# A change to a kernel

A Trainium2 kernel in raw Bass for eight cores. Each change is traced through the code before it is run; then its result is given, and at the end why.

## The inputs

From the reference program:

~~~python
kernel_name = 'mk_recurrent_d1_jaxref_4096_7d2f2f'
def setup_inputs(seed: int = 0):
    np.random.seed(seed)
    _w = jnp.asarray
    def _L0_attn_setup():
        import jax, jax.numpy as jnp
        import numpy as np
        B, T, H, S, F, G = (2, 2048, 4096, 1024, 9984, 6)
        GRAD_ORDER_MIN = 4
        THD = 2.5
        key = jax.random.key(seed)
        ks = jax.random.split(key, 9)
        sc = 0.02
        hidden_states = jax.random.normal(ks[0], (B, T, H), jnp.float32)
        up_w = jax.random.normal(ks[1], (S, H), jnp.float32) * sc
        gate_w = jax.random.normal(ks[2], (S, H), jnp.float32) / np.sqrt(H)
        local_point = jax.random.normal(ks[3], (S,), jnp.float32)
        local_approx_output = jax.random.normal(ks[4], (H, S), jnp.float32) * sc
        fuse_weight = jax.random.normal(ks[5], (H, S, G), jnp.float32) * sc
        discount_factor = jnp.asarray(np.cumsum(np.log(np.arange(1, G + 1, dtype=np.float64))), jnp.float32)
        ffn_gate_w = jax.random.normal(ks[6], (F, H), jnp.float32) * sc
        ffn_up_w = jax.random.normal(ks[7], (F, H), jnp.float32) * sc
        ffn_down_w = jax.random.normal(ks[8], (H, F), jnp.float32) * sc
        return {'hidden_states': hidden_states, 'up_w': up_w, 'gate_w': gate_w, 'local_point': local_point, 'local_approx_output': local_approx_output, 'fuse_weight': fuse_weight, 'discount_factor': discount_factor, 'ffn_gate_w': ffn_gate_w, 'ffn_up_w': ffn_up_w, 'ffn_down_w': ffn_down_w}
    _L0_attn_in = _L0_attn_setup()
    def _L0_ffn_setup():
        import jax, jax.numpy as jnp
        import numpy as np
        MAX_THRESHOLD = 1.0 / 8.0
        SCALING = 32.0 / 16.0
        key = jax.random.key(seed)
        ks = jax.random.split(key, 8)
        B_, S, D, O, E, R = (4, 2048, 4096, 4096, 8, 16)
        sd = 1.0 / np.sqrt(D)
        return {'x': jax.random.normal(ks[0], (B_, S, D), jnp.float32), 'W_base': jax.random.normal(ks[1], (O, D), jnp.float32) * sd, 'b_base': jax.random.normal(ks[2], (O,), jnp.float32) * 0.01, 'W_gate': jax.random.normal(ks[3], (E, D), jnp.float32) * sd, 'W_thr': jax.random.normal(ks[4], (1, D), jnp.float32) * sd, 'b_thr': jax.random.normal(ks[5], (1,), jnp.float32) * 0.01, 'A': jax.random.normal(ks[6], (E, R, D), jnp.float32) * sd, 'B': jax.random.normal(ks[7], (O,), jnp.float32)[None, :, None] * jnp.zeros((E, O, R), jnp.float32) + jax.random.normal(jax.random.fold_in(key, 7), (E, O, R), jnp.float32) * (1.0 / np.sqrt(R))}
    _L0_ffn_in = _L0_ffn_setup()
    _d = {
        "L0_attn_hidden_states": _L0_attn_in["hidden_states"],
        "L0_attn_up_w": _L0_attn_in["up_w"],
        "L0_attn_gate_w": _L0_attn_in["gate_w"],
        "L0_attn_local_point": _L0_attn_in["local_point"],
        "L0_attn_local_approx_output": _L0_attn_in["local_approx_output"],
        "L0_attn_fuse_weight": _L0_attn_in["fuse_weight"],
        "L0_attn_discount_factor": _L0_attn_in["discount_factor"],
        "L0_attn_ffn_gate_w": _L0_attn_in["ffn_gate_w"],
        "L0_attn_ffn_up_w": _L0_attn_in["ffn_up_w"],
        "L0_attn_ffn_down_w": _L0_attn_in["ffn_down_w"],
        "L0_ffn_W_base": _L0_ffn_in["W_base"],
        "L0_ffn_b_base": _L0_ffn_in["b_base"],
        "L0_ffn_W_gate": _L0_ffn_in["W_gate"],
        "L0_ffn_W_thr": _L0_ffn_in["W_thr"],
        "L0_ffn_b_thr": _L0_ffn_in["b_thr"],
        "L0_ffn_A": _L0_ffn_in["A"],
        "L0_ffn_B": _L0_ffn_in["B"],
    }
    _x0 = _d["L0_attn_hidden_states"]
    _d["L0_attn_hidden_states"] = jax.random.normal(jax.random.fold_in(jax.random.key(seed), 1), (4, 4096, 4096), dtype=_x0.dtype)
    del _x0
    return _d
~~~

## The kernel

This version passes the check below. Parts that the changes do not touch are left out, as marked.

~~~python
from contextlib import ExitStack
import numpy as np
import concourse.bass as bass
import concourse.mybir as mybir
from concourse.bass_utils import run_bass_kernel_spmd
F32 = mybir.dt.float32
BF16 = mybir.dt.bfloat16
AF = mybir.ActivationFunctionType
ALU = mybir.AluOpType
AX = mybir.AxisListType
NCORE = 8
H = 4096
EPS = 1e-5
UP = 103
U_MOE = 8
U_D = 9
U_G = 87
NU = 2 * UP
NE = 128
KP = 67
PH = ((0, 17), (17, 17), (34, 17), (51, 16))
PROD_BLK = (0, 1, 2, 3, 4, 5, 6)
DBLK = 8192
EBLK = 8704
BXW = 60928
RAWW = 8704
SW = 2176
X11, W22, Y21, Z12 = 0, 1, 2, 3
SEMS = ("CST", "MST", "MSI", "BTB", "RW0", "RW1", "SQ", "ST", "LA", "LV", "NX", "BS",
        "PR", "SU", "DL", "TP", "AB", "CB", "TS", "KT0", "KT1",
        "HL", "MT", "GT", "MV", "MA", "WT", "WH",
        "K4", "K1", "V3", "F0", "F2", "E1", "C1", "C2", "YR", "ZR", "XR", "WR",
        "GC", "GM", "DC", "DM", "SC", "SM", "OC", "OM", "LC", "LM", "FC", "FM", "PF")
def is8(U):
    return U < NU and U % UP < U_D
def pr(U, p):
    if U < NU:
        tp, u = divmod(U, UP)
        return tp * 730 + (8 * u if u <= U_D else 72 + 7 * (u - U_D)) + p + 1
    return 1460 + 7 * (U - NU) + p + 1
def su(U, i):
    return 5 * (so(U) - 1) + i + 1
def so(U):
    if U < NU:
        tp, u = divmod(U, UP)
        return tp * 94 + u - U_D + 1
    return 188 + U - NU + 1
def rw(U):
    return 16 * (U // 2 + 1)
def npair(U):
    return 16 if U < NU else PH[(U - NU) // 16 % 4][1]
def e_of(U):
    e = U - NU
    return e // 64, e // 16 % 4, e % 16
def final(U):
    return U >= NU and e_of(U)[1] == 3
def fo(U):
    tp, _, h = e_of(U)
    return tp * 16 + h + 1
def tpn(tp, sc, i):
    return 7 * (tp * 4 + sc) + i + 1
def cb(tp, sc, op, i):
    return 2 * (tp * 28 + sc * 7 + op) + i + 1
def kt_b(tp, sc, op):
    return tp * 67 + sc * 7 + op
def kt_d(tp, i):
    return tp * 67 + 28 + i
def stored(kt):
    return 16 * (kt // 2 + 1)
def nx(tp, j):
    return 2 * (tp * 16 + j + 1)
def s_done(tp, kp, h):
    return 16 * (tp * 16 + h + 1) if kp == 0 else 16 * (tp * 32 + (kp - 1) * 16 + h + 1)
def build():
    nc = bass.Bass("TRN2", target_bir_lowering=False)
    EI = dict(kind="ExternalInput")
    x_q = nc.dram_tensor("x_q", [2, 4, 128, 8192], F32, **EI)
    wx = nc.dram_tensor("wx", [UP, 128, 8192], F32, **EI)
    we = nc.dram_tensor("we", [16, 128, KP * 512], F32, **EI)
    btb = nc.dram_tensor("btb", [128, H], F32, **EI)
    cstd = nc.dram_tensor("cstd", [128, 16], F32, **EI)
    mstd = nc.dram_tensor("mstd", [128, 164], F32, **EI)
    indd = nc.dram_tensor("indd", [8, 128], F32, **EI)
    out_d = nc.dram_tensor("out", [2, 16, 128, 2048], F32, kind="ExternalOutput")
    kd = nc.dram_tensor("kd", [2, 4, 7, 128, EBLK], BF16, kind="Internal")
    g_d = nc.dram_tensor("g_d", [2, 16, 128, 2048], F32, kind="Internal")
    s_d = nc.dram_tensor("s_d", [2, 16, 128, 2048], F32, kind="Internal")
    bx = nc.alloc_sbuf_tensor("bx", [128, BXW], BF16)
    raw = nc.alloc_sbuf_tensor("raw", [128, 2 * RAWW], BF16)
    sums = nc.alloc_sbuf_tensor("sums", [128, 5 * SW], BF16)
    misc = nc.alloc_sbuf_tensor("misc", [128, 8464], F32)
    miscb = misc.bitcast(BF16)
    P0 = nc.alloc_psum_tensor("P0", [128, 2048], F32)
    P1 = nc.alloc_psum_tensor("P1", [128, 2048], F32)
    def f(a, n):
        return misc[:, a:a + n]
    def quads(buf0, q, n=1):
        return misc[:, buf0 + q * 512:buf0 + (q + n) * 512]
    CST = 8448
    neglp, eps_c, c_bc = 0, 8, 9
    TILE0 = 2 * 6656
    CROSS0 = 2 * 6144
    DEL, PP, QQ = 0, 2048, 4096
    VA, VB = f(0, 512), f(512, 512)
    SG = 2048
    LG, HH = 1024, 4096
    WTB = miscb[0:8, 2048:3072]
    SMALL = 1536
    WHB = 2 * 5120
    MST = 5632
    GTB = 2048
    STG, SLD, GLD = 1024, 3072, 5120
    ones = sums[:, 2048:2176]
    ident = f(MST, 128)
    ind = miscb[0:8, 2 * (MST + 164):2 * (MST + 164) + 128]
    sq = [miscb[:, k * 1024:(k + 1) * 1024] for k in range(4)]
    l_mean, l_var, l_r = f(2048, 1024), f(3072, 1024), f(5120, 1024)
    m_bf = miscb[:, 8192:9216]
    def cst(c):
        return misc[:, CST + c:CST + c + 1]
    def bias_g(c):
        return misc[:, MST + 128 + c:MST + 129 + c]
    def tile(par, b, n=1):
        if par:
            return bx[:, 57344 + b * 512:57344 + (b + n) * 512]
        return miscb[:, TILE0 + b * 512:TILE0 + (b + n) * 512]
    def tile3(par):
        if par:
            return bass.AP(bx, 57344, [[BXW, 128], [512, 7], [1, 512]])
        return bass.AP(miscb, TILE0, [[16928, 128], [512, 7], [1, 512]])
    def cross(par, q):
        if par:
            return raw[:, q * RAWW + 8192:q * RAWW + 8704]
        return miscb[:, CROSS0 + q * 512:CROSS0 + (q + 1) * 512]
    def cross2(par):
        if par:
            return bass.AP(raw, 8192, [[2 * RAWW, 128], [RAWW, 2], [1, 512]])
        return bass.AP(miscb, CROSS0, [[16928, 128], [512, 2], [1, 512]])
    def two(ap):
        return ap.rearrange("p (a b) -> p a b", a=2)
    def wq(U, q, j):
        o = (U % 2) * RAWW + j * 512 + q * 128
        return raw[:, o:o + 128]
    def wqs(U, q):
        n = npair(U)
        return bass.AP(raw, (U % 2) * RAWW + q * 128, [[2 * RAWW, 128], [512, n], [1, 128]])
    def sm(i, j):
        return sums[:, i * SW + j * 128:i * SW + (j + 1) * 128]
    def sms(i, n):
        return bass.AP(sums, i * SW, [[5 * SW, 128], [128, n], [1, 128]])
    def blk(U, b, j):
        o = b * (DBLK if U < NU else EBLK) + j * 512
        return bx[:, o:o + 512]
    def bxs(b, nb, j, nj):
        return bass.AP(bx, b * DBLK + j * 512, [[BXW, 128], [DBLK, nb], [1, nj * 512]])
    with ExitStack() as ctx:
        sem = {name: ctx.enter_context(nc.semaphore(name)) for name in SEMS}
        XL = [ctx.enter_context(nc.semaphore(f"XL{d}")) for d in range(16)]
        BL = [ctx.enter_context(nc.semaphore(f"BL{b}")) for b in range(7)]
        RW = (sem["RW0"], sem["RW1"])
        KT = (sem["KT0"], sem["KT1"])
        block = ctx.enter_context(nc.Block())
        @block.sync
        def _(sync):
            def store_tile(kt, tp, k):
                sync.wait_ge(sem["TS"], kt + 1)
                sync.dma_start(
                    out=kd[tp, k // 17, :, :, (k % 17) * 512:(k % 17) * 512 + 512].rearrange("b p c -> p b c"),
                    in_=tile3(kt % 2)).then_inc(KT[kt % 2], 16)
            def load_phase(ph, b):
                U = NU + 16 * ph
                sync.wait_ge(sem["PR"], pr(U - 1, b if ph else min(b + 1, 6)))
                if ph == 0 and b == 0:
                    sync.wait_ge(KT[0], stored(132))
                    sync.wait_ge(KT[1], stored(133))
                n = PH[ph % 4][1] * 512
                sync.dma_start(out=bx[:, b * EBLK:b * EBLK + n],
                               in_=kd[ph // 4, ph % 4, b, :, 0:n]).then_inc(BL[b], 16)
            def load_sg(U, part):
                tp, _, h = e_of(U)
                c = 1024 if part == "C" else 0
                sync.wait_ge(sem["S" + part], s_done(tp, 2, h))
                if fo(U) > 1:
                    sync.wait_ge(sem["F" + part], fo(U) - 1)
                sync.dma_start(out=f(SLD + c, 1024), in_=s_d[tp, h, :, c:c + 1024]).then_inc(sem["L" + part], 16)
                sync.dma_start(out=f(GLD + c, 1024), in_=g_d[tp, h, :, c:c + 1024]).then_inc(sem["L" + part], 16)
            sync.dma_start(out=f(CST, 16), in_=cstd[:, :]).then_inc(sem["CST"], 16)
            for tp in range(2):
                for sc in range(4):
                    for op in range(7):
                        store_tile(kt_b(tp, sc, op), tp, op * 4 + sc)
                sync.wait_ge(sem["TP"], tpn(tp, 3, 6))
                sync.wait_ge(sem["CB"], cb(tp, 3, 6, 1))
                sync.dma_start(out=f(MST, 164), in_=mstd[:, :]).then_inc(sem["MST"], 16)
                for i in range(39):
                    if tp == 0 and 2 <= i < 34:
                        tq, j = divmod(i - 2, 16)
                        sync.dma_start(
                            out=out_d[tq, j, :, :].rearrange("p (q c) -> p q c", q=4),
                            in_=x_q[tq, :, :, j * 512:(j + 1) * 512].rearrange("q p c -> p q c")
                        ).then_inc(sem["PF"], 16)
                    store_tile(kt_d(tp, i), tp, 28 + i)
                for j in range(16):
                    U = tp * UP + U_G + j
                    sync.wait_ge(sem["YR"], so(U))
                    sync.wait_ge(sem["ZR"], so(U))
                    sync.dma_start(out=g_d[tp, j, :, 1024:2048], in_=f(GTB + 1024, 1024)).then_inc(sem["GC"], 16)
                    sync.wait_ge(sem["XR"], so(U))
                    sync.wait_ge(sem["WR"], so(U))
                    sync.dma_start(out=g_d[tp, j, :, 0:1024], in_=f(GTB, 1024)).then_inc(sem["GM"], 16)
            for b in range(7):
                load_phase(0, b)
            sync.wait_ge(sem["GC"], 512)
            sync.wait_ge(sem["GM"], 512)
            for e in range(NE):
                U = NU + e
                tp, kp, h = e_of(U)
                last = h == 15 and e + 1 < NE
                nxt = e + 1 < NE and final(U + 1)
                if nxt:
                    load_sg(U + 1, "C")
                if last:
                    for b in range(5):
                        load_phase(e // 16 + 1, b)
                if kp == 0:
                    sync.wait_ge(sem["YR"], so(U))
                    sync.wait_ge(sem["ZR"], so(U))
                    sync.dma_start(out=s_d[tp, h, :, 1024:2048], in_=f(STG + 1024, 1024)).then_inc(sem["DC"], 16)
                if last:
                    for b in range(5, 7):
                        load_phase(e // 16 + 1, b)
                if nxt:
                    load_sg(U + 1, "M")
                if kp == 0:
                    sync.wait_ge(sem["C1"], so(U))
                    sync.wait_ge(sem["C2"], so(U))
                    sync.dma_start(out=s_d[tp, h, :, 0:1024], in_=f(STG, 1024)).then_inc(sem["DM"], 16)
        @block.gpsimd
        def _(gpsimd):
            def load_w(U):
                if U >= NU + NE:
                    return
                if U >= 2:
                    if is8(U - 2):
                        gpsimd.wait_ge(sem["PR"], pr(U - 2, 7))
                    else:
                        gpsimd.wait_ge(sem["PR"], pr(U - 2, 1))
                        gpsimd.wait_ge(sem["SU"], su(U - 2, 4))
                if U < NU:
                    src, n = wx[U % UP, :, :], 8192
                else:
                    tp, kp, h = e_of(U)
                    src, n = we[h, :, PH[kp][0] * 512:(PH[kp][0] + PH[kp][1]) * 512], PH[kp][1] * 512
                o = (U % 2) * RAWW
                gpsimd.dma_start(out=raw[:, o:o + n], in_=src).then_inc(RW[U % 2], 16)
            def load_x(tp, d):
                q, g = 2 * (d // 8) + d % 2, d % 8 // 2
                if tp:
                    gpsimd.wait_ge(sem["PR"], pr(UP - 1, 6 if q >= 2 else 4))
                o = (3 + q) * DBLK + g * 2048
                gpsimd.dma_start(out=bx[:, o:o + 2048],
                                 in_=x_q[tp, q, :, g * 2048:(g + 1) * 2048]).then_inc(XL[d], 16)
            for tp in range(2):
# ... lines 264 to 268 left out
                for u in range(UP):
                    U = tp * UP + u
                    load_w(U + 2)
                    if u == U_D:
                        gpsimd.wait_ge(sem["MST"], 16 * (tp + 1))
                        gpsimd.dma_start(out=ind, in_=indd[:, :]).then_inc(sem["MSI"], 16)
                    if u == U_D + 40:
                        gpsimd.wait_ge(sem["WH"], 2 * (tp + 1))
                        gpsimd.dma_start(out=miscb[:, 2048:4096], in_=btb[:, 0:2048]).then_inc(sem["BTB"], 16)
                        gpsimd.dma_start(out=miscb[:, 8192:10240], in_=btb[:, 2048:4096]).then_inc(sem["BTB"], 16)
                if tp == 0:
                    for d in range(16):
                        load_x(1, d)
            gpsimd.wait_ge(sem["PF"], 512)
            for e in range(NE):
                U = NU + e
                tp, kp, h = e_of(U)
                load_w(U + 2)
                if kp == 1 or kp == 2:
                    gpsimd.wait_ge(sem["YR"], so(U))
                    gpsimd.wait_ge(sem["ZR"], so(U))
                    name = "DC" if kp == 1 else "SC"
                    gpsimd.wait_ge(sem[name], s_done(tp, kp - 1, h))
                    gpsimd.dma_start(out=s_d[tp, h, :, 1024:2048], in_=f(STG + 1024, 1024),
                                     accum_op=ALU.add).then_inc(sem["SC"], 16)
                    gpsimd.wait_ge(sem["C1"], so(U))
                    gpsimd.wait_ge(sem["C2"], so(U))
                    name = "DM" if kp == 1 else "SM"
                    gpsimd.wait_ge(sem[name], s_done(tp, kp - 1, h))
                    gpsimd.dma_start(out=s_d[tp, h, :, 0:1024], in_=f(STG, 1024),
                                     accum_op=ALU.add).then_inc(sem["SM"], 16)
                if kp == 3:
                    gpsimd.wait_ge(sem["FC"], fo(U))
                    gpsimd.dma_start(out=out_d[tp, h, :, 1024:2048], in_=f(STG + 1024, 1024),
                                     accum_op=ALU.add).then_inc(sem["OC"], 16)
                    gpsimd.wait_ge(sem["FM"], fo(U))
                    gpsimd.dma_start(out=out_d[tp, h, :, 0:1024], in_=f(STG, 1024),
                                     accum_op=ALU.add).then_inc(sem["OM"], 16)
            gpsimd.wait_ge(sem["OC"], 512)
            gpsimd.wait_ge(sem["OM"], 512)
        @block.tensor
        def _(tensor):
            def bank(P, q):
                return P[:, q * 512:(q + 1) * 512]
            def product(U, P, q, lhs, b, start):
                n = npair(U)
                if U >= NU and (U - NU) % 16 == 0:
                    tensor.wait_ge(BL[b], 16 * ((U - NU) // 16 + 1))
                for j in range(n):
                    mm = tensor.matmul(bank(P, q), lhs(j), blk(U, b, j), start=start and j == 0,
                                       stop=j == n - 1, skip_group_check=not start)
                mm.then_inc(sem["PR"], 1)
            def seven(U):
                n = so(U)
                tensor.wait_ge(RW[U % 2], rw(U))
                if n > 1:
                    tensor.wait_ge(sem["YR"], n - 1)
                product(U, P0, Y21, lambda j: wq(U, 3, j), 0, True)
                if n > 1:
                    tensor.wait_ge(sem["ZR"], n - 1)
                product(U, P0, Z12, lambda j: wq(U, 0, j), 1, True)
                tensor.wait_ge(sem["SU"], su(U, 0))
                if n > 1:
# ... lines 332 to 334 left out
                tensor.wait_ge(sem["K4"], n)
                product(U, P0, Y21, lambda j: sm(1, j), 3, False)
                tensor.wait_ge(sem["SU"], su(U, 2))
                tensor.wait_ge(sem["V3"], n)
                product(U, P0, Z12, lambda j: sm(2, j), 4, False)
                if U < NU and U % UP >= U_G:
                    g_adds(U, n)
                tensor.wait_ge(sem["SU"], su(U, 3))
                if U < NU and U % UP == U_D:
                    tensor.wait_ge(sem["BS"], 16 * (U // UP + 1))
                tensor.wait_ge(sem["K1"], n)
                product(U, P0, X11, lambda j: sm(3, j), 5, False)
                moe = U < NU and U % UP >= U_G
                if moe:
                    j, tp = U % UP - U_G, U // UP
                    tensor.wait_ge(sem["E1"], n)
                    tensor.matmul(bank(P0, Z12), btile(j), whq(1), start=False, stop=True,
                                  skip_group_check=True)
                tensor.wait_ge(sem["SU"], su(U, 4))
# ... lines 354 to 358 left out
            def btile(c):
                o = 2048 + c * 128 if c < 16 else 8192 + (c - 16) * 128
                return miscb[:, o:o + 128]
            def whq(t):
                return miscb[:, WHB + t * 512:WHB + (t + 1) * 512]
            def g_adds(U, n):
                j, tp = U % UP - U_G, U // UP
                tensor.wait_ge(sem["BTB"], 32 * (tp + 1))
                tensor.wait_ge(sem["F2"], n)
                tensor.matmul(bank(P0, Y21), btile(j + 16), whq(0), start=False, stop=True,
                              skip_group_check=True)
                tensor.wait_ge(sem["K1"], n)
                tensor.matmul(bank(P0, X11), btile(j), whq(0), start=False, stop=True,
                              skip_group_check=True)
            def eight(U, P, by_pair):
                steps = ((X11, 0, 3), (Z12, 0, 6), (Y21, 2, 3), (W22, 2, 6),
                         (X11, 1, 5), (Z12, 1, 4), (Y21, 3, 5), (W22, 3, 4))
                tensor.wait_ge(RW[U % 2], rw(U))
                if by_pair:
                    for j in range(16):
                        tensor.wait_ge(sem["NX"], nx(U // UP, j))
                        for p, (q, w, b) in enumerate(steps):
                            mm = tensor.matmul(bank(P, q), wq(U, w, j), blk(U, b, j), start=p < 4 and j == 0,
                                               stop=p >= 4 and j == 15)
                            if j == 15:
                                mm.then_inc(sem["PR"], 1)
# ... lines 385 to 387 left out
            for tp in range(2):
# ... lines 389 to 405 left out
                for sc in range(4):
                    U = tp * UP + 2 * sc
# ... lines 408 to 422 left out
                for u in range(U_D, U_G):
                    seven(tp * UP + u)
                    if u == U_D + 3:
                        tensor.wait_ge(sem["HL"], 4 * (tp + 1))
                        tensor.wait_ge(sem["MST"], 16 * (tp + 1))
                        for t in range(8):
                            mm = tensor.transpose(P1[:, t * 12:t * 12 + 9],
                                                  misc[0:9, LG + t * 128:LG + (t + 1) * 128], ident[0:9, 0:9])
                        mm.then_inc(sem["MT"], 1)
                    if u == U_D + 5:
# ... lines 433 to 450 left out
        def _(vector):
            def bank(P, q, n=1):
                return P[:, q * 512:(q + n) * 512]
            def wsum(U, i):
                if U >= NU + NE:
                    return
                n = npair(U)
                if i == 0:
                    vector.wait_ge(RW[U % 2], rw(U))
                a, b, op = ((0, 3, ALU.add), (2, 3, ALU.add), (0, 1, ALU.add),
                            (1, 3, ALU.subtract), (2, 0, ALU.subtract))[i]
                if not is8(U - 1):
                    vector.wait_ge(sem["PR"], pr(U - 1, 2 + i))
                vector.tensor_tensor(sms(i, n), wqs(U, a), wqs(U, b), op).then_inc(sem["SU"], 1)
            def tile_sums(kt):
                par = kt % 2
                vector.tensor_tensor(two(tile(par, 0, 2)), cross2(par), two(tile(par, 3, 2)), ALU.subtract)
                vector.tensor_tensor(tile(par, 2), tile(par, 3), tile(par, 4), ALU.add)
                vector.tensor_tensor(tile(par, 5), cross(par, 0), tile(par, 4), ALU.add)
                vector.tensor_tensor(tile(par, 6), cross(par, 1), tile(par, 3), ALU.add).then_inc(sem["TS"], 1)
            def power_sums(tp, sc, op):
                vector.wait_ge(sem["CB"], cb(tp, sc, op, 1))
                tile_sums(kt_b(tp, sc, op))
            def powers(tp, sc):
                d, P, Q = f(DEL, 2048), f(PP, 2048), f(QQ, 2048)
                U = tp * UP + 2 * sc
# ... lines 477 to 507 left out
            def sgq(q, n=1):
                return quads(SG, q, n)
            def seven(U):
                n, fin = so(U), final(U)
                down = U >= NU
                up = (not down) and U_D <= U % UP < U_G and (U % UP - U_D) % 2 == 1
                ahead = U + 1 if U + 1 != UP else NU + NE
                kt = kt_d(U // UP, (U % UP - U_D) // 2) if up else 0
                par = kt % 2
                vector.wait_ge(sem["PR"], pr(U, 1))
                vector.wait_ge(sem["K4"], n)
                vector.tensor_tensor(VA, bank(P0, Z12), VA, ALU.add).then_inc(sem["V3"], 1)
                wsum(ahead, 0)
                vector.wait_ge(sem["V3"], n)
                vector.wait_ge(sem["K1"], n)
                vector.tensor_tensor(VB, VB, VA, ALU.add).then_inc(sem["F0"], 1)
                vector.wait_ge(sem["PR"], pr(U, 3))
                vector.wait_ge(sem["F0"], n)
                vector.tensor_tensor(VB, VB, bank(P0, Y21), ALU.subtract).then_inc(sem["F2"], 1)
                if up:
                    vector.wait_ge(sem["YR"], n - 1)
                    vector.tensor_tensor(cross(par, 0), bank(P0, Y21), sgq(2), ALU.mult).then_inc(sem["YR"], 1)
                if fin:
                    vector.wait_ge(sem["LC"], 32 * fo(U))
                    if fo(U) % 16 == 1:
                        vector.wait_ge(sem["SC"], s_done(e_of(U)[0], 2, 15))
                    else:
                        vector.wait_ge(sem["OC"], 16 * (fo(U) - 1))
                    vector.tensor_tensor(quads(STG, 2), bank(P0, Y21), quads(SLD, 2), ALU.add).then_inc(sem["YR"], 1)
                wsum(ahead, 1)
                vector.wait_ge(sem["PR"], pr(U, 4))
                vector.tensor_tensor(VA, VA, bank(P0, Z12), ALU.subtract).then_inc(sem["E1"], 1)
                if up:
                    vector.wait_ge(sem["ZR"], n - 1)
                    vector.tensor_tensor(cross(par, 1), bank(P0, Z12), sgq(3), ALU.mult).then_inc(sem["ZR"], 1)
                if fin:
                    vector.tensor_tensor(quads(STG, 3), bank(P0, Z12), quads(SLD, 3), ALU.add).then_inc(sem["ZR"], 1)
                    vector.wait_ge(sem["YR"], n)
                    vector.wait_ge(sem["ZR"], n)
                    vector.tensor_tensor(quads(STG, 2, 2), quads(STG, 2, 2), quads(GLD, 2, 2),
                                         ALU.mult).then_inc(sem["FC"], 1)
                wsum(ahead, 2)
                vector.wait_ge(sem["PR"], pr(U, 5))
                vector.wait_ge(sem["E1"], n)
                if down and not fin:
                    if U > NU:
                        stage_free(U, "M")
                    vector.tensor_tensor(quads(STG, 0), bank(P0, X11), VA, ALU.add).then_inc(sem["C1"], 1)
                else:
                    vector.tensor_tensor(VA, bank(P0, X11), VA, ALU.add).then_inc(sem["C1"], 1)
                if up:
                    vector.wait_ge(sem["C1"], n)
                    if kt >= 2:
                        vector.wait_ge(KT[par], stored(kt - 2))
                    vector.tensor_tensor(tile(par, 3), VA, sgq(0), ALU.mult).then_inc(sem["XR"], 1)
                if fin:
                    vector.wait_ge(sem["LM"], 32 * fo(U))
                    vector.wait_ge(sem["C1"], n)
                    stage_free(U, "M")
                    vector.tensor_tensor(quads(STG, 0), VA, quads(SLD, 0), ALU.add).then_inc(sem["XR"], 1)
                wsum(ahead, 3)
                vector.wait_ge(sem["PR"], pr(U, 6))
                vector.wait_ge(sem["F2"], n)
                if down and not fin:
                    vector.tensor_tensor(quads(STG, 1), bank(P0, W22), VB, ALU.add).then_inc(sem["C2"], 1)
                else:
                    vector.tensor_tensor(VB, bank(P0, W22), VB, ALU.add).then_inc(sem["C2"], 1)
                if up:
                    vector.wait_ge(sem["C2"], n)
                    vector.tensor_tensor(tile(par, 4), VB, sgq(1), ALU.mult).then_inc(sem["WR"], 1)
                    vector.wait_ge(sem["WR"], n)
                    vector.wait_ge(sem["XR"], n)
                    vector.wait_ge(sem["YR"], n)
                    vector.wait_ge(sem["ZR"], n)
                    tile_sums(kt)
                if fin:
                    vector.wait_ge(sem["C2"], n)
                    vector.tensor_tensor(quads(STG, 1), VB, quads(SLD, 1), ALU.add).then_inc(sem["WR"], 1)
                    vector.wait_ge(sem["WR"], 188 + fo(U))
                    vector.tensor_tensor(quads(STG, 0, 2), quads(STG, 0, 2), quads(GLD, 0, 2),
                                         ALU.mult).then_inc(sem["FM"], 1)
                wsum(ahead, 4)
            def stage_free(U, part):
                tp, kp, h = e_of(U - 1)
                if kp == 3:
                    vector.wait_ge(sem["O" + part], 16 * fo(U - 1))
                else:
                    name = ("S" if kp else "D") + part
                    vector.wait_ge(sem[name], s_done(tp, kp, h))
            def softmax(tp):
                o = SMALL
                def bc(a):
                    return bass.AP(misc, a, [[8464, 128], [1, 8], [0, 8]])
                def m3(a):
                    return bass.AP(misc, a, [[8464, 128], [8, 8], [1, 8]])
                gt = bass.AP(misc, o, [[8464, 128], [9, 8], [1, 8]])
                ex, wt = m3(o + 96), m3(o + 160)
                mx, ws, rws, sg, mk = o + 224, o + 232, o + 240, o + 248, o + 256
                n0, a0 = 12 * tp, 3 * tp
                vector.wait_ge(sem["MA"], a0 + 1)
                vector.reduce_max(f(mx, 8), gt, axis=AX.X).then_inc(sem["MV"], 1)
# ... lines 609 to 617 left out
                vector.wait_ge(sem["MV"], n0 + 5)
                vector.scalar_tensor_tensor(ex, bc(sg), -0.125, ex, ALU.mult, ALU.add).then_inc(sem["MV"], 1)
                vector.wait_ge(sem["MV"], n0 + 6)
                vector.tensor_scalar_max(ex, ex, 0.0).then_inc(sem["MV"], 1)
# ... lines 622 to 625 left out
                vector.wait_ge(sem["MV"], n0 + 9)
                vector.tensor_tensor(f(ws, 8), f(ws, 8), f(mk, 8), ALU.add).then_inc(sem["MV"], 1)
                vector.wait_ge(sem["MV"], n0 + 10)
                vector.reciprocal(f(rws, 8), f(ws, 8)).then_inc(sem["MV"], 1)
                vector.wait_ge(sem["MV"], n0 + 11)
                vector.tensor_tensor(wt, ex, bc(rws), ALU.mult).then_inc(sem["MV"], 1)
            for tp in range(2):
# ... lines 633 to 656 left out
                for q in range(4):
                    vector.tensor_tensor(bxs(2, 1, 4 * q, 4), bxs(3, 1, 4 * q, 4), bxs(4, 1, 4 * q, 4),
                                         ALU.add).then_inc(sem["BS"], 1)
                for sc in range(4):
                    powers(tp, sc)
                vector.wait_ge(sem["PR"], pr(tp * UP + U_MOE, 7))
                for q in range(4):
                    vector.tensor_tensor(bxs(5, 1, 4 * q, 4), bxs(5, 1, 4 * q, 4), bxs(4, 1, 4 * q, 4),
                                         ALU.add).then_inc(sem["BS"], 1)
                for q in range(4):
                    vector.tensor_tensor(bxs(6, 1, 4 * q, 4), bxs(6, 1, 4 * q, 4), bxs(3, 1, 4 * q, 4),
                                         ALU.add).then_inc(sem["BS"], 1)
                for u in range(U_D, UP):
                    seven(tp * UP + u)
# ... lines 671 to 681 left out
        def _(scalar):
            def bank(P, q, n=1):
                return P[:, q * 512:(q + n) * 512]
            def cast(tp, sc, op):
                kt = kt_b(tp, sc, op)
                par = kt % 2
                src = (P0, f(PP, 2048), f(QQ, 2048))[0 if op == 0 else 2 - op % 2]
                kw = dict(scale=cst(c_bc + op - 1)) if op else {}
                scalar.wait_ge(sem["TP"], tpn(tp, sc, (0, 0, 1, 2, 3, 5, 6)[op]))
                if kt >= 2:
                    scalar.wait_ge(KT[par], stored(kt - 2))
                scalar.activation(tile(par, 3, 2), src[:, 0:1024], AF.Copy, **kw).then_inc(sem["CB"], 1)
                if kt >= 2:
                    scalar.wait_ge(sem["TS"], kt - 1)
                scalar.activation(cross2(par), two(src[:, 1024:2048]), AF.Copy, **kw).then_inc(sem["CB"], 1)
            def seven(U):
                n, u, tp = so(U), U % UP, U // UP
                down = U >= NU
                scalar.wait_ge(sem["PR"], pr(U, 0))
                if down and U > NU:
                    va_free(U - 1)
                elif n > 1:
                    scalar.wait_ge(sem["XR"], n - 1)
                scalar.activation(VA, bank(P0, Y21), AF.Copy).then_inc(sem["K4"], 1)
                scalar.wait_ge(sem["PR"], pr(U, 2))
                if down and U > NU:
                    vb_free(U - 1)
                elif n > 1:
                    scalar.wait_ge(sem["WR"], n - 1)
                scalar.activation(VB, bank(P0, X11), AF.Copy).then_inc(sem["K1"], 1)
                if down:
                    if not final(U):
                        scalar.wait_ge(sem["F2"], n)
                        if U > NU:
                            stage_free(U)
                        else:
                            scalar.wait_ge(sem["GC"], 512)
                            scalar.wait_ge(sem["GM"], 512)
                        scalar.activation(quads(STG, 2), bank(P0, Y21), AF.Copy).then_inc(sem["YR"], 1)
                        scalar.wait_ge(sem["E1"], n)
                        scalar.activation(quads(STG, 3), bank(P0, Z12), AF.Copy).then_inc(sem["ZR"], 1)
                elif u >= U_G:
                    j = u - U_G
# ... lines 725 to 728 left out
                    if k:
                        scalar.wait_ge(sem["GC"], 16 * k)
                    scalar.activation(quads(GTB, 2), bank(P0, Y21), AF.Silu,
                                      bias=bias_g(j + 16)).then_inc(sem["YR"], 1)
                    scalar.wait_ge(sem["C1"], n)
                    if k:
                        scalar.wait_ge(sem["GM"], 16 * k)
                    scalar.activation(quads(GTB, 0), VA, AF.Silu, bias=bias_g(j)).then_inc(sem["XR"], 1)
                    scalar.wait_ge(sem["PR"], pr(U, 6))
                    scalar.activation(quads(GTB, 3), bank(P0, Z12), AF.Silu, bias=bias_g(j)).then_inc(sem["ZR"], 1)
                    scalar.wait_ge(sem["C2"], n)
                    scalar.activation(quads(GTB, 1), VB, AF.Silu, bias=bias_g(j + 16)).then_inc(sem["WR"], 1)
                elif (u - U_D) % 2 == 0:
                    scalar.wait_ge(sem["F2"], n)
                    if n > 1:
                        scalar.wait_ge(sem["YR"], n - 1)
                    scalar.activation(quads(SG, 2), bank(P0, Y21), AF.Silu).then_inc(sem["YR"], 1)
                    scalar.wait_ge(sem["E1"], n)
                    if n > 1:
                        scalar.wait_ge(sem["ZR"], n - 1)
                    scalar.activation(quads(SG, 3), bank(P0, Z12), AF.Silu).then_inc(sem["ZR"], 1)
                    scalar.wait_ge(sem["C1"], n)
                    scalar.activation(quads(SG, 0), VA, AF.Silu).then_inc(sem["XR"], 1)
                    scalar.wait_ge(sem["C2"], n)
                    scalar.activation(quads(SG, 1), VB, AF.Silu).then_inc(sem["WR"], 1)
            def va_free(U):
                if final(U):
                    scalar.wait_ge(sem["XR"], 188 + fo(U))
                else:
                    scalar.wait_ge(sem["C1"], so(U))
            def vb_free(U):
                if final(U):
                    scalar.wait_ge(sem["WR"], 188 + fo(U))
                else:
                    scalar.wait_ge(sem["C2"], so(U))
            def stage_free(U):
                tp, kp, h = e_of(U - 1)
                if kp == 3:
                    scalar.wait_ge(sem["OC"], 16 * fo(U - 1))
                else:
                    name = "SC" if kp else "DC"
                    scalar.wait_ge(sem[name], s_done(tp, kp, h))
            scalar.wait_ge(sem["CST"], 16)
            scalar.activation(f(CST + c_bc, 6), f(CST + c_bc, 6), AF.Exp, scale=-1.0).then_inc(sem["LA"], 1)
            for tp in range(2):
                if tp:
                    for name in ("XR", "YR", "ZR", "WR"):
                        scalar.wait_ge(sem[name], so(UP - 1))
                    scalar.wait_ge(sem["GC"], 256)
                    scalar.wait_ge(sem["GM"], 256)
                for ht in range(32):
                    m, j = divmod(ht, 16)
                    if j % 4 == 0:
                        for t in range(2):
# ... lines 783 to 792 left out
                for sc in range(4):
                    U = tp * UP + 2 * sc
                    if sc:
                        scalar.wait_ge(sem["TP"], tpn(tp, sc - 1, 6))
                    for p, q in ((4, X11), (5, Z12), (6, Y21), (7, W22)):
                        scalar.wait_ge(sem["PR"], pr(U, p))
                        scalar.activation(quads(DEL, q), bank(P1, q), AF.Identity,
                                          bias=cst(neglp + (sc if q in (X11, Z12) else sc + 4))).then_inc(sem["DL"], 1)
                    for op in range(5):
                        cast(tp, sc, op)
# ... lines 803 to 807 left out
                U = tp * UP + U_MOE
# ... lines 809 to 811 left out
                scalar.wait_ge(sem["PR"], pr(U, 5))
                scalar.activation(f(HH + 512, 512), bank(P1, Z12), AF.Copy).then_inc(sem["HL"], 1)
                scalar.wait_ge(sem["PR"], pr(U, 6))
                scalar.activation(misc[0:9, LG:LG + 512], P1[0:9, 1024:1536], AF.Copy).then_inc(sem["HL"], 1)
                scalar.wait_ge(sem["PR"], pr(U, 7))
                scalar.activation(misc[0:9, LG + 512:LG + 1024], P1[0:9, 512:1024], AF.Copy).then_inc(sem["HL"], 1)
                for u in range(U_D, UP):
                    seven(tp * UP + u)
# ... lines 820 to 854 left out
    def units(w):
        m, k = w.shape[0] // 256, w.shape[1] // 256
        return w.reshape(2, m, 128, 2, k, 128).transpose(1, 5, 4, 0, 3, 2).reshape(m, 128, k * 512)
# ... lines 858 to 892 left out
def kernel(**inputs):
    shared, xq = host_prep(inputs)
    nc = build()
    in_maps = [dict(shared, x_q=xq[c]) for c in range(NCORE)]
    res = run_bass_kernel_spmd(nc, in_maps, core_ids=list(range(NCORE)))
    out = np.empty((NCORE, 2, 2, 512, 2, 16, 128), np.float32)
    for c in range(NCORE):
        oc = np.asarray(res.results[c]["out"], np.float32).reshape(2, 16, 128, 4, 512)
        for q, (fh, th) in enumerate(((0, 0), (1, 1), (1, 0), (0, 1))):
            out[c, :, th, :, fh] = oc[:, :, :, q, :].transpose(0, 3, 1, 2)
    return out.reshape(4, 4096, 4096)
~~~

## The check

Each version is built for the chip and then run in the instruction-level simulator with its race detector on. The run must end, and the outputs must be finite and agree with the reference within bounds. A version can fail by a data race, a semaphore race, a deadlock, NaN or inf, wrong values, a read of memory that it has not written, or a refusal by the build. The simulator fills memory that was never written with NaN and refuses most reads of bytes that still belong to an earlier tile.

## Change 1, to the kernel above

~~~diff
--- before.py
+++ after.py
@@ -30,7 +30,7 @@
         "PR", "SU", "DL", "TP", "AB", "CB", "TS", "KT0", "KT1",
         "HL", "MT", "GT", "MV", "MA", "WT", "WH",
         "K4", "K1", "V3", "F0", "F2", "E1", "C1", "C2", "YR", "ZR", "XR", "WR",
-        "GC", "GM", "DC", "DM", "SC", "SM", "OC", "OM", "LC", "LM", "FC", "FM", "PF")
+        "GC", "GM", "DC", "DM", "SC", "SM", "OC", "OM", "LSC", "LSM", "LGC", "LGM", "FC", "FM", "PF")
 def is8(U):
     return U < NU and U % UP < U_D
 def pr(U, p):
@@ -110,6 +110,8 @@
     MST = 5632
     GTB = 2048
     STG, SLD, GLD = 1024, 3072, 5120
+    def res(U):
+        return STG if e_of(U)[2] % 2 else SLD
     ones = sums[:, 2048:2176]
     ident = f(MST, 128)
     ind = miscb[0:8, 2 * (MST + 164):2 * (MST + 164) + 128]
@@ -176,14 +178,19 @@
                 n = PH[ph % 4][1] * 512
                 sync.dma_start(out=bx[:, b * EBLK:b * EBLK + n],
                                in_=kd[ph // 4, ph % 4, b, :, 0:n]).then_inc(BL[b], 16)
-            def load_sg(U, part):
+            def load_s(U, part):
                 tp, _, h = e_of(U)
                 c = 1024 if part == "C" else 0
-                sync.wait_ge(sem["S" + part], s_done(tp, 2, h))
+                sync.wait_ge(sem["S" + part], s_done(tp, 2, h if h != 1 else 15))
+                if fo(U) > 2 and h != 1:
+                    sync.wait_ge(sem["O" + part], 16 * (fo(U) - 2))
+                sync.dma_start(out=f(res(U) + c, 1024), in_=s_d[tp, h, :, c:c + 1024]).then_inc(sem["LS" + part], 16)
+            def load_g(U, part):
+                tp, _, h = e_of(U)
+                c = 1024 if part == "C" else 0
                 if fo(U) > 1:
                     sync.wait_ge(sem["F" + part], fo(U) - 1)
-                sync.dma_start(out=f(SLD + c, 1024), in_=s_d[tp, h, :, c:c + 1024]).then_inc(sem["L" + part], 16)
-                sync.dma_start(out=f(GLD + c, 1024), in_=g_d[tp, h, :, c:c + 1024]).then_inc(sem["L" + part], 16)
+                sync.dma_start(out=f(GLD + c, 1024), in_=g_d[tp, h, :, c:c + 1024]).then_inc(sem["LG" + part], 16)
             sync.dma_start(out=f(CST, 16), in_=cstd[:, :]).then_inc(sem["CST"], 16)
             for tp in range(2):
                 for sc in range(4):
@@ -218,7 +225,9 @@
                 last = h == 15 and e + 1 < NE
                 nxt = e + 1 < NE and final(U + 1)
                 if nxt:
-                    load_sg(U + 1, "C")
+                    load_s(U + 1, "C")
+                    load_s(U + 1, "M")
+                    load_g(U + 1, "C")
                 if last:
                     for b in range(5):
                         load_phase(e // 16 + 1, b)
@@ -230,7 +239,7 @@
                     for b in range(5, 7):
                         load_phase(e // 16 + 1, b)
                 if nxt:
-                    load_sg(U + 1, "M")
+                    load_g(U + 1, "M")
                 if kp == 0:
                     sync.wait_ge(sem["C1"], so(U))
                     sync.wait_ge(sem["C2"], so(U))
@@ -299,10 +308,10 @@
                                      accum_op=ALU.add).then_inc(sem["SM"], 16)
                 if kp == 3:
                     gpsimd.wait_ge(sem["FC"], fo(U))
-                    gpsimd.dma_start(out=out_d[tp, h, :, 1024:2048], in_=f(STG + 1024, 1024),
+                    gpsimd.dma_start(out=out_d[tp, h, :, 1024:2048], in_=f(res(U) + 1024, 1024),
                                      accum_op=ALU.add).then_inc(sem["OC"], 16)
                     gpsimd.wait_ge(sem["FM"], fo(U))
-                    gpsimd.dma_start(out=out_d[tp, h, :, 0:1024], in_=f(STG, 1024),
+                    gpsimd.dma_start(out=out_d[tp, h, :, 0:1024], in_=f(res(U), 1024),
                                      accum_op=ALU.add).then_inc(sem["OM"], 16)
             gpsimd.wait_ge(sem["OC"], 512)
             gpsimd.wait_ge(sem["OM"], 512)
@@ -528,12 +537,9 @@
                     vector.wait_ge(sem["YR"], n - 1)
                     vector.tensor_tensor(cross(par, 0), bank(P0, Y21), sgq(2), ALU.mult).then_inc(sem["YR"], 1)
                 if fin:
-                    vector.wait_ge(sem["LC"], 32 * fo(U))
-                    if fo(U) % 16 == 1:
-                        vector.wait_ge(sem["SC"], s_done(e_of(U)[0], 2, 15))
-                    else:
-                        vector.wait_ge(sem["OC"], 16 * (fo(U) - 1))
-                    vector.tensor_tensor(quads(STG, 2), bank(P0, Y21), quads(SLD, 2), ALU.add).then_inc(sem["YR"], 1)
+                    vector.wait_ge(sem["LSC"], 16 * fo(U))
+                    vector.tensor_tensor(quads(res(U), 2), bank(P0, Y21), quads(res(U), 2),
+                                         ALU.add).then_inc(sem["YR"], 1)
                 wsum(ahead, 1)
                 vector.wait_ge(sem["PR"], pr(U, 4))
                 vector.tensor_tensor(VA, VA, bank(P0, Z12), ALU.subtract).then_inc(sem["E1"], 1)
@@ -541,10 +547,12 @@
                     vector.wait_ge(sem["ZR"], n - 1)
                     vector.tensor_tensor(cross(par, 1), bank(P0, Z12), sgq(3), ALU.mult).then_inc(sem["ZR"], 1)
                 if fin:
-                    vector.tensor_tensor(quads(STG, 3), bank(P0, Z12), quads(SLD, 3), ALU.add).then_inc(sem["ZR"], 1)
+                    vector.tensor_tensor(quads(res(U), 3), bank(P0, Z12), quads(res(U), 3),
+                                         ALU.add).then_inc(sem["ZR"], 1)
+                    vector.wait_ge(sem["LGC"], 16 * fo(U))
                     vector.wait_ge(sem["YR"], n)
                     vector.wait_ge(sem["ZR"], n)
-                    vector.tensor_tensor(quads(STG, 2, 2), quads(STG, 2, 2), quads(GLD, 2, 2),
+                    vector.tensor_tensor(quads(res(U), 2, 2), quads(res(U), 2, 2), quads(GLD, 2, 2),
                                          ALU.mult).then_inc(sem["FC"], 1)
                 wsum(ahead, 2)
                 vector.wait_ge(sem["PR"], pr(U, 5))
@@ -561,10 +569,9 @@
                         vector.wait_ge(KT[par], stored(kt - 2))
                     vector.tensor_tensor(tile(par, 3), VA, sgq(0), ALU.mult).then_inc(sem["XR"], 1)
                 if fin:
-                    vector.wait_ge(sem["LM"], 32 * fo(U))
+                    vector.wait_ge(sem["LSM"], 16 * fo(U))
                     vector.wait_ge(sem["C1"], n)
-                    stage_free(U, "M")
-                    vector.tensor_tensor(quads(STG, 0), VA, quads(SLD, 0), ALU.add).then_inc(sem["XR"], 1)
+                    vector.tensor_tensor(quads(res(U), 0), VA, quads(res(U), 0), ALU.add).then_inc(sem["XR"], 1)
                 wsum(ahead, 3)
                 vector.wait_ge(sem["PR"], pr(U, 6))
                 vector.wait_ge(sem["F2"], n)
@@ -582,9 +589,10 @@
                     tile_sums(kt)
                 if fin:
                     vector.wait_ge(sem["C2"], n)
-                    vector.tensor_tensor(quads(STG, 1), VB, quads(SLD, 1), ALU.add).then_inc(sem["WR"], 1)
+                    vector.tensor_tensor(quads(res(U), 1), VB, quads(res(U), 1), ALU.add).then_inc(sem["WR"], 1)
+                    vector.wait_ge(sem["LGM"], 16 * fo(U))
                     vector.wait_ge(sem["WR"], 188 + fo(U))
-                    vector.tensor_tensor(quads(STG, 0, 2), quads(STG, 0, 2), quads(GLD, 0, 2),
+                    vector.tensor_tensor(quads(res(U), 0, 2), quads(res(U), 0, 2), quads(GLD, 0, 2),
                                          ALU.mult).then_inc(sem["FM"], 1)
                 wsum(ahead, 4)
             def stage_free(U, part):
~~~

### Trace

**Step 1. The hunks, in order.**
- SEMS: "LC" and "LM" become "LSC", "LSM", "LGC", "LGM".
- `res(U)`: STG (words 1024 to 3071) for odd h, SLD (3072 to 5119) for even h.
- `load_sg` splits into `load_s` (s_d into `res(U)`, LS semaphores) and `load_g` (g_d into GLD, LG semaphores). `load_s` waits on S, and on O at `16 * (fo(U) - 2)`. `load_g` keeps the F wait.
- Sync loop: both halves of `load_s`, then `load_g` C; `load_g` M comes later.
- gpsimd: the out DMAs read `res(U)`.
- Vector, final units: adds and multiplies run in place on `res(U)`. The waits on SC/OC and the final `stage_free(U, "M")` go; waits on LSC, LGC, LSM and LGM arrive.

**Step 2. Names and operands.** No printed use of LC or LM remains. Two semaphores are added to 53 + 16 + 7 = 76, below the 256 on the core, of which some are reserved. Buffers do not grow: SLD ends at 5120, where GLD starts, and GLD ends at 7168. The in-place vector operands are fp32 in SBUF, plus one PSUM input, which the Trainium skill's PSUM page allows (at most one tensor input from PSUM). Output and input of each in-place add have identical access patterns. `build`'s local `res` is not the `res` in `kernel`. Legal.

**Step 3. Is STG free when h=1 is loaded?** This load is issued at e=48. The previous users of STG are the kp=2 units, whose last accumulate DMAs read STG at h=15. The wait is `s_done(tp, 2, h if h != 1 else 15)`: tp=0 gives 16*(16+15+1) = 512, tp=1 gives 1024. Those are the totals of SC and SM at that point, so every staging DMA has landed. Unit h=0 uses SLD, so nothing else is writing STG then. Closed by that wait, for each half.

**Step 4. Is SLD free for h=0?** At e=47, fo=1: `fo(U) > 2` is false, and the kp 0 to 2 units never use SLD; the store of s uses STG. At e=111, fo=17: the wait is O ≥ 240, fo 15, h=14, the last even unit of tp=0. The data for h=0 is finished at S ≥ 16*17 = 272 for tp=0. This closes in terms of which count is intended; what the count proves is taken up in step 7.

**Step 5. Is there a deadlock?** At e=48+h, sync needs O of fo(U)-1 before loading for U+1, and that out DMA depends on unit U-1 only. `load_g` C needs FC ≥ fo(U), and FC of U needs LSC and LGC of U, both issued one iteration earlier (`load_g` M late in that iteration serves FM). gpsimd issues OC and OM of U-1 after FC and FM of U-1, before its waits for U. At e=47, `load_s` M needs SM 272, reached at unit e=32, whose inputs do not depend on this sync position: phase 2's blocks were loaded at e=31. No cycle.

**Step 6. Is each LS wait met by one DMA only?** The vector waits `LSC >= 16 * fo(U)`. Unit fo=1 needs LSC ≥ 16. Sync issues load 1 at e=47, then load 2 at e=48. What stands between them on the sync queue is: `load_g` C without a wait (fo=1), `load_phase` waits on PR, `load_g` M without a wait, then S ≥ 512 for load 2. None of these is a wait on LSC or on an instruction that follows the vector's LSC wait. PR of unit e=47 and the SC DMA of e=47 both precede the vector's work on e=48. So load 2 may be issued, and may increment LSC, before load 1 is known complete and before the vector's wait for 16 has passed.

A middle trip: load 5 follows O ≥ 48 (fo 3), and at that point the queue has waited on FC ≥ 3 and FM ≥ 3, while the wait LSC ≥ 64 belongs to unit 4. FC of 3 proves LSC reached 48 only. So loads 4 and 5 can be in flight together on one counter. The last trip is the same: loads 31 and 32.

The old code did not have this. `load_sg` waited `F` of fo-1 before issuing load fo, and F of fo-1 came after the LC/LM wait of fo-1, so the next load was always ordered behind the previous wait. The split keeps that F wait only in `load_g`; for `load_s` it is gone.

The Trainium skill's DMA page says a semaphore counts up to 16 engine completions, that issue order on a queue does not order completion, and that two in-flight DMAs sharing one semaphore can satisfy a "≥ 16·(k+1)" wait with the later one's partial increments. That is the case of loads 4 and 5: LSC ≥ 64 can be met by part of load 4 and part of load 5. The two loads go to different buffers (SLD and STG), so buffer parity does not help; the semaphore is not split by parity as RW0/RW1 and KT0/KT1 are. The finding stands for LSC.

**Step 7. Does O have the same fault?** Formerly the vector waited OC ≥ 16*(fo-1) before writing STG, so one out DMA per half was in flight. Now unit fo=2 writes STG with no wait on O of fo=1, so FC=2 can follow while the out DMA of fo=1 is still running, and gpsimd issues the second one: between them it waits only FM and `load_w`'s PR and SU. Load 3 waits OC ≥ 16, which both DMAs can feed. If it passes early, load 3 overwrites SLD while out DMA 1 reads it. This is the same kind of fault. The closing waits OC ≥ 512 and OM ≥ 512 are totals and are sound. The wait O ≥ 256 before e=64's staging is also a total of what was issued so far.

**Step 8. Are the LG semaphores sound?** `load_g` fo waits F ≥ fo-1, and FC of fo-1 follows `LGC >= 16 * fo(U)` of that unit; FM likewise follows LGM. One load per half is outstanding, and GLD is not overwritten before the multiply has read it. Closed.

**Step 9. Other waits on the final path.** XR, YR, ZR and WR still gain one increment per final unit, so `va_free` and `vb_free` at 188 + fo hold. The multiply waits YR and ZR at n, and WR at 188+fo; the `quads(res(U), 0)` add is earlier on the vector queue, and XR is not waited before the multiply reads quad 0. That was so before: in the old text only WR was waited as well, with other vector instructions (`wsum`, the C2 add) in between. It is unchanged by this edit and weaker than step 6.

**Step 10. Weighing.** The forecast is a failure by semaphore race. The LSC fault comes first, already between loads 1 and 2, and is present by structure since no printed line orders the second load behind the first wait. The OC/OM fault follows at load 3. A data race or stale values would be consequences of the same early wait, so they rank below it.

Verdict before the run: it fails with a semaphore race (chance of passing: 5 in 100).

### Result

The version failed with a semaphore race.

~~~text
SemaphoreRace: DVE (I-54802) waits for semaphore $148 LSC >= 32, which can be met by SP (I-708) (incremented it to 32) and also by SP (I-717) (incremented it to 48): on hardware the wait may pass after either.
~~~

## Trying a fix

Step 6 found this fault. DVE's `LSC >= 32` is unit fo=2's wait; SP's I-708 is load 2 and I-717 load 3, counting to 32 and 48. Each `load_s` must follow its predecessor's completion. Step 7's OC/OM slip gets the same order on gpsimd.

~~~diff
--- before.py
+++ after.py
@@ -185,4 +185,6 @@
                 if fo(U) > 2 and h != 1:
                     sync.wait_ge(sem["O" + part], 16 * (fo(U) - 2))
+                if fo(U) > 1:
+                    sync.wait_ge(sem["LS" + part], 16 * (fo(U) - 1))
                 sync.dma_start(out=f(res(U) + c, 1024), in_=s_d[tp, h, :, c:c + 1024]).then_inc(sem["LS" + part], 16)
             def load_g(U, part):
@@ -309,7 +311,11 @@
                 if kp == 3:
                     gpsimd.wait_ge(sem["FC"], fo(U))
+                    if fo(U) > 1:
+                        gpsimd.wait_ge(sem["OC"], 16 * (fo(U) - 1))
                     gpsimd.dma_start(out=out_d[tp, h, :, 1024:2048], in_=f(res(U) + 1024, 1024),
                                      accum_op=ALU.add).then_inc(sem["OC"], 16)
                     gpsimd.wait_ge(sem["FM"], fo(U))
+                    if fo(U) > 1:
+                        gpsimd.wait_ge(sem["OM"], 16 * (fo(U) - 1))
                     gpsimd.dma_start(out=out_d[tp, h, :, 0:1024], in_=f(res(U), 1024),
                                      accum_op=ALU.add).then_inc(sem["OM"], 16)
~~~

Load fo is issued only once LSC or LSM holds 16*(fo-1), so its increments follow all that an earlier wait counts; OC and OM get the same order. Every new wait counts DMAs that its own queue issued earlier, so no cycle appears. Both buffers and the early loads stay. The remaining risk is a data race on STG or SLD that the first message hid; the O and S waits seem to cover reuse. Chance of passing: 88 in 100.

The patched version passed the check.

The run confirms that the check reports nothing more; the patched version was not run on a chip. The patch cures the fault but gives up overlap: consecutive loads of s, and consecutive out DMAs, of one half no longer run together. "Each `load_s` must follow its predecessor's completion" is too strong: that holds while one counter serves both buffers, and a counter per buffer would also do. No run tested the OC/OM lines alone.

## Why change 1 failed

The rule here is that, where the waiting engine does not already know the counted DMAs complete, a DMA's increment outside a wait's count must be ordered after the wait or after the increments counted. Before the change, `load_sg` put the F wait of fo-1 in front of each later load of s, so it came behind the previous load's wait. A chip could meet the fault as well: by the Trainium skill's DMA page, two DMAs in flight can fill a shared count early, so the add could read stale s.

The trace in hindsight. The forecast was right, and step 6 decided it: `load_s` lost the F wait while its counter stayed shared by both buffers. One sentence of step 6 is too strong: no wait in the changed code makes the SC DMA of e=47 land before the vector's work on e=48, and the finding needs only that this DMA does not depend on unit 1's wait for 16. Its list of what stands between loads 1 and 2 also leaves out the SM wait of `load_s` M, which changes nothing. Step 10's "already between loads 1 and 2" does not hold: load 2 waits only for S ≥ 512 and earlier PR counts, but before unit 1's wait the tensor has waited on BL for the `load_phase` DMAs issued behind load 1 on the sync queue, and the message names the next pair. The XR wait that step 9 finds absent before the multiply is not one that the check asks for: the kernel before the change and the patched version both pass without it.

The result settles step 6's doubt for LSC; LSM is not named. Step 7's second fault, OC and OM, was not reported, and the patched version mends it unreported: out DMA 2 of a half is issued only after out DMA 1 has landed, so load 3's wait of 16 cannot be filled by both. Step 6 rested on the sync block and the vector's `seven`, which are printed; step 5 had to do without some left-out lines of the tensor's `seven`.

To carry over. When a load is double-buffered or moved ahead of a wait, check whether the next DMA on its counter can be issued both before the consumer's wait for the previous one has passed and before the previous one has landed. If it can, give each buffer its own semaphore, with each refill ordered behind the wait for the fill before it, or issue the next DMA only after the previous one's full count. Check the counter of the DMAs that empty the buffers in the same way.
